# A change to a kernel

A Trainium2 kernel in raw Bass. Each change is traced through the code before it is run; then its result is given, and at the end why.

## The inputs

From the reference program:

~~~python
kernel_name = 'mk_conv_seq_d2_conv_nchw256_r2_99af2b'
~~~

The reference program's inputs, by name, type and shape:

~~~text
x: float32 [16, 128, 32, 32]
L0_conv_conv_w: float32 [128, 128]
L0_conv_bn_gamma: float32 [128]
L0_conv_bn_beta: float32 [128]
L0_conv_convW_w: float32 [128, 256, 3, 3]
L0_conv_convW_b: float32 [128]
L0_conv_bnW_gamma: float32 [128]
L0_conv_bnW_beta: float32 [128]
L1_conv_W: float32 [128, 128]
L1_conv_b: float32 [128]
~~~

## The kernel

This version passes the check below. Lines that stand in the diff are not repeated here, as marked.

~~~python
# ... lines 1 to 7 stand in the diff
    ACT = mybir.ActivationFunctionType
    IMAGES, CH, H, W = x.shape
    PIX = H * W
    HALF = PIX // 2
    BANDS = 4
    BAND = PIX // BANDS
    BANK = 512
    BH, BW = H // 2, W // 2
    TAPS = 9
    PITCH = W + 1
    SPLIT = (H + 2) * PITCH + 1
    COLS = H * PITCH + 1
    ROWS = H + 1
    EPS = 1e-5
# ... lines 22 to 29 stand in the diff
    with ctx:
        def sb(name, shape, dt=fp32):
            return ctx.enter_context(nc.sbuf_tensor(name, shape, dt))
        def sem(name):
            return ctx.enter_context(nc.semaphore(name))
        def at(ap, off, dims):
            return bass.AP(ap.tensor, ap.offset + off, [list(ap.ap[0])] + [list(d) for d in dims])
        y = sb("y", [CH, (IMAGES * ROWS + 1) * W])
        z = sb("z", [CH, IMAGES, PIX])
        x_hi = [sb(f"x_hi{k}", [CH, SPLIT], fp32r) for k in range(2)]
        x_lo = [sb(f"x_lo{k}", [CH, SPLIT], fp32r) for k in range(2)]
        r_hi = [sb(f"r_hi{k}", [CH, SPLIT], fp32r) for k in range(2)]
        r_lo = [sb(f"r_lo{k}", [CH, SPLIT], fp32r) for k in range(2)]
        w3_hi = sb("w3_hi", [CH, 2 * TAPS * CH], fp32r)
        w3_lo = sb("w3_lo", [CH, 2 * TAPS * CH], fp32r)
        w1 = sb("w1", [CH, CH])
        w2 = sb("w2", [CH, CH])
        sorted_cols = sb("sorted_cols", [CH, 3 * COLS])
        col_lo, col_mid, col_hi = (sorted_cols[:, k * COLS:(k + 1) * COLS] for k in range(3))
        row_pairs = [sorted_cols[:, k * PIX:(k + 1) * PIX] for k in range(2)]
        odd_rows = [sorted_cols[:, 2 * PIX + k * HALF:2 * PIX + (k + 1) * HALF] for k in range(2)]
        W3_SLOTS = -(-2 * TAPS * CH // PIX)
        w3_raw = at(z[:, IMAGES - W3_SLOTS, :], 0, [[1, 2 * TAPS * CH]])
        syn = sb("syn", [CH, PIX])
        vec = sb("vec", [CH, 6])
        g1, b1, cb3, g3, b3, cb2 = (vec[:, k:k + 1] for k in range(6))
# ... lines 56 to 74 stand in the diff
        odd_kept = sem("odd_kept")
        rows_split = sem("rows_split")
        bands_made = sem("bands_made")
        dve_done = sem("dve_done")
        pool_passed = sem("pool_passed")
        act_passed = sem("act_passed")
        syn_half = sem("syn_half")
        w3_hi_set = sem("w3_hi_set")
        w3_ready = sem("w3_ready")
        sgn_ready = sem("sgn_ready")
        var1_ready = sem("var1_ready")
        sd1_ready = sem("sd1_ready")
        bn1_ready = sem("bn1_ready")
        bands_normed = sem("bands_normed")
        r_made = sem("r_made")
        x_hi_set = sem("x_hi_set")
        r_hi_set = sem("r_hi_set")
        x_split = sem("x_split")
        r_split = sem("r_split")
        conv_done = sem("conv_done")
        y_kept = sem("y_kept")
        shift_set = sem("shift_set")
        squares_summed = sem("squares_summed")
        med_made = sem("med_made")
        var3_ready = sem("var3_ready")
# ... lines 100 to 106 stand in the diff
        out_sent = sem("out_sent")
        def slot(n):
            return y[:, bass.ds(n * (ROWS * W) + W, PIX)]
        def zslot(n):
            return z[:, n, :] if isinstance(n, int) else z[:, bass.ds(n, 1), :].rearrange("p a q -> p (a q)")
        def inner(t):
            return at(t[:, :], PITCH + 1, [[PITCH, H], [1, W]])
        def rows(ap):
            return ap.rearrange("p (h w) -> p h w", w=W)
        def fl(t):
            return t.bitcast(fp32)
        def even_rows(ap):
            return at(ap, 0, [[2 * W, BH], [1, W]])
        def other_rows(ap):
            return at(ap, W, [[2 * W, BH], [1, W]])
# ... lines 122 to 131 stand in the diff
                    n = g * XQ + k
                    sp.dma_start(slot(n), x_img[:, bass.ds(n, 1), :]).then_inc(x_in[k], 16)
            with sp.Fori(0, IMAGES) as n:
                sp.wait_ge(out_ready, n + 1)
                sp.dma_start(out_img[:, bass.ds(n, 1), :], slot(n)).then_inc(out_sent, 16)
            sp.wait_ge(out_sent, 16 * IMAGES)
        @block.gpsimd
        def _(pool):
            G = nc.gpsimd
# ... lines 141 to 146 stand in the diff
                G.memset(at(f, 2 * PITCH, [[PITCH, H - 1]]), 0.0)
                G.memset(f[:, (H + 1) * PITCH:SPLIT], 0.0)
# ... lines 149 to 156 stand in the diff
                analyse_columns(n, n % 2)
            pool.wait_ge(w3_ready, 2)
            with pool.Fori(2, PAIRS) as p:
                for k in range(2):
                    analyse_columns(p * 2 + k, k)
            def prepare(n, k):
                passed(bands_normed, n + 1)
                zb = zslot(n)
                a_h = at(zb, 0, [[BAND, 2], [1, BAND]])
                v_d = at(zb, HALF, [[BAND, 2], [1, BAND]])
                G.tensor_tensor(at(syn[:, :], 0, [[HALF, 2], [2, BAND]]), a_h, v_d, ALU.add)
                G.tensor_tensor(at(syn[:, :], 1, [[HALF, 2], [2, BAND]]), a_h, v_d, ALU.subtract).then_inc(syn_half, 1)
                passed(syn_half, n - 1)
                low, high = rows(syn[:, 0:HALF]), rows(syn[:, HALF:PIX])
                G.tensor_tensor(even_rows(zb), low, high, ALU.add)
                G.tensor_tensor(other_rows(zb), low, high, ALU.subtract).then_inc(r_made, 1)
                passed(x_hi_set, n + 1)
                G.tensor_tensor(inner(x_lo[k]), rows(slot(n)), fl(inner(x_hi[k])), ALU.subtract).then_inc(x_split, 1)
                passed(r_hi_set, n + 1)
                G.tensor_tensor(inner(r_lo[k]), rows(zslot(n)), fl(inner(r_hi[k])), ALU.subtract).then_inc(r_split, 1)
            pool.wait_ge(r_made, 2)
            pool.wait_ge(x_split, 2)
            pool.wait_ge(r_split, 2)
# ... lines 180 to 188 stand in the diff
                return ps[:, k, b * BANK:(b + 1) * BANK]
            def through_w1(n):
                pe.wait_ge(x_in[n % XQ], 16 * (n // XQ + 1))
                if n >= 2:
                    pe.wait_ge(rows_split, n - 1)
                for b in range(2):
                    mm = nc.tensor.matmul(banks(one_ps, n % 2, b), w1[:, :], slot(n)[:, b * BANK:(b + 1) * BANK],
# ... lines 196 to 219 stand in the diff
                if n == LEAD:
# ... lines 221 to 262 stand in the diff
                for k in range(2):
                    pe.wait_ge(out_ready, p * 2 + k - 1)
# ... lines 265 to 274 stand in the diff
                nc.scalar.activation(inner(x_hi[k]), rows(slot(n)), ACT.Identity).then_inc(x_hi_set, 1)
            def split_w3(half):
                c = half * TAPS * CH
                nc.scalar.activation(w3_hi[:, c:c + TAPS * CH], w3_raw[:, c:c + TAPS * CH], ACT.Identity).then_inc(w3_hi_set, 1)
            def keep_odd(n, k):
                act.wait_ge(z_made, n + 1)
                nc.scalar.activation(rows(odd_rows[k]), other_rows(one_ps[:, k, :]), ACT.Identity).then_inc(odd_kept, 1)
            keep_odd(0, 0)
            keep_odd(1, 1)
# ... lines 284 to 293 stand in the diff
                    act.wait_ge(rows_split, p * 2 + k - 1)
                    keep_odd(p * 2 + k, k)
            def norm_bands(n):
                zb = zslot(n)
                for b in range(BANDS):
                    ins = nc.scalar.activation(zb[:, b * BAND:(b + 1) * BAND], zb[:, b * BAND:(b + 1) * BAND],
                                               ACT.Relu, bias=bn1[:, 5, b:b + 1], scale=bn1[:, 4, b:b + 1])
                ins.then_inc(bands_normed, 1)
            def split_r(n, k):
                act.wait_ge(r_made, n + 1)
                act.sem_inc(act_passed, 1)
                nc.scalar.activation(inner(r_hi[k]), rows(zslot(n)), ACT.Identity).then_inc(r_hi_set, 1)
            act.wait_ge(var1_ready, 1)
            nc.scalar.sqrt(bn1[:, 1, :], bn1[:, 0, :]).then_inc(sd1_ready, 1)
            act.wait_ge(bn1_ready, 1)
            norm_bands(0)
# ... lines 310 to 323 stand in the diff
                    nc.scalar.mul(neg_shift[:, :], y_sum[:, 0:1], -1.0 / PIX).then_inc(shift_set, 1)
                    act.wait_ge(shift_set, 1)
                square_y(conv_ps[:, k, :], y_sq[:, bass.ds(n, 1)])
                split_r(n + 2, k)
# ... lines 328 to 353 stand in the diff
            def after(base, back=0):
                dve.wait_ge(dve_done, base + (count[0] - back))
            def step(ins):
                count[0] += 1
                ins.then_inc(dve_done, 1)
            def chain(*args, op):
                step(op(*args))
                after(0)
# ... lines 362 to 370 stand in the diff
                for b in range(BANDS):
                    ins = V.bn_stats(stats1[:, b, bass.ds(p, 1), :].rearrange("c a s -> c (a s)"),
                                     at(two, b * BAND, [[PIX, 2], [1, BAND]]))
                return ins
            for n in range(2):
                analyse_rows(n, n)
            for n in range(2):
                dve.wait_ge(x_hi_set, n + 1)
                V.tensor_tensor(inner(x_lo[n]), rows(slot(n)), fl(inner(x_hi[n])), ALU.subtract).then_inc(x_split, 1)
            for n in range(2):
                dve.wait_ge(bands_made, n + 1)
                analyse_rows(n + 2, n)
                c = (1 - n) * TAPS * CH
                dve.wait_ge(w3_hi_set, n + 1)
                V.tensor_tensor(w3_lo[:, c:c + TAPS * CH], w3_raw[:, c:c + TAPS * CH], fl(w3_hi[:, c:c + TAPS * CH]),
                                ALU.subtract).then_inc(w3_ready, 1)
            band_stats(0)
            with dve.Fori(2, PAIRS) as p:
                for k in range(2):
                    n = p * 2 + k
# ... lines 391 to 397 stand in the diff
            after(0)
            for b in range(BANDS):
                step(V.bn_aggr(mv1[:, b, :], stats1[:, b, :, :].rearrange("c a s -> c (a s)")))
            after(0)
            V.tensor_scalar(bn1[:, 0, :], mv1[:, :, 1], EPS, None, ALU.add).then_inc(var1_ready, 1)
            def newton(out_r, t, v, s):
                chain(out_r, s, op=V.reciprocal)
                chain(t, out_r, out_r, ALU.mult, op=V.tensor_tensor)
                chain(t, t, v, ALU.mult, op=V.tensor_tensor)
                chain(t, t, -0.5, 1.5, ALU.mult, ALU.add, op=V.tensor_scalar)
                chain(out_r, out_r, t, ALU.mult, op=V.tensor_tensor)
            dve.wait_ge(var1_ready, 1)
            dve.wait_ge(sd1_ready, 1)
            newton(bn1[:, 2, :], bn1[:, 3, :], bn1[:, 0, :], bn1[:, 1, :])
            chain(bn1[:, 4, :], bn1[:, 2, :], g1, 0.5, ALU.mult, ALU.mult, op=V.tensor_scalar)
            chain(bn1[:, 3, :], mv1[:, :, 0], bn1[:, 4, :], ALU.mult, op=V.tensor_tensor)
            chain(bn1[:, 2, 0:1], b1, 0.5, None, ALU.mult, op=V.tensor_scalar)
            V.tensor_scalar(bn1[:, 5, :], bn1[:, 3, :], -1.0, bn1[:, 2, 0:1], ALU.mult, ALU.add).then_inc(bn1_ready, 1)
            for t in (col_lo, col_mid, col_hi):
                step(V.memset(at(t, 0, [[PITCH, H + 1]]), LOW))
            def prepare(n, k):
                zb = zslot(n)
                a_h = at(zb, 0, [[BAND, 2], [1, BAND]])
                v_d = at(zb, HALF, [[BAND, 2], [1, BAND]])
                dve.wait_ge(bands_normed, n + 1)
                step(V.tensor_tensor(at(syn[:, :], 0, [[HALF, 2], [2, BAND]]), a_h, v_d, ALU.add))
                step(V.tensor_tensor(at(syn[:, :], 1, [[HALF, 2], [2, BAND]]), a_h, v_d, ALU.subtract))
                after(0)
                low, high = rows(syn[:, 0:HALF]), rows(syn[:, HALF:PIX])
                step(V.tensor_tensor(even_rows(zb), low, high, ALU.add))
                V.tensor_tensor(other_rows(zb), low, high, ALU.subtract).then_inc(r_made, 1)
                dve.wait_ge(r_hi_set, n + 1)
                V.tensor_tensor(inner(r_lo[k]), rows(zb), fl(inner(r_hi[k])), ALU.subtract).then_inc(r_split, 1)
            for n in range(2):
                prepare(n, n)
            after(0)
            def median(n, base, kept, pair0=0, pairs=BH):
                r0, nr = 2 * pair0, 2 * pairs
                top = y[:, bass.ds(n * (ROWS * W) + r0 * W, (nr + 2) * W)]
                res = z[:, bass.ds(n, 1), :].rearrange("p a q -> p (a q)")
                dve.wait_ge(y_kept, kept)
                even = at(top, W, [[2 * W, pairs], [1, W]])
                odd = at(top, 2 * W, [[2 * W, pairs], [1, W]])
                third = at(top, 0, [[2 * W, pairs], [3 * W, 2], [1, W]])
                def sorted_rows(off):
                    return at(tmp1, off, [[W, pairs], [1, W]])
                def twice(off):
                    return at(tmp1, off, [[W, pairs], [0, 2], [1, W]])
                def cols(t):
                    return at(t, r0 * PITCH + 1, [[2 * PITCH, pairs], [PITCH, 2], [1, W]])
                step(V.tensor_tensor(sorted_rows(0), even, odd, ALU.min))
                step(V.tensor_tensor(sorted_rows(HALF), even, odd, ALU.max))
                after(base, 1)
                step(V.tensor_tensor(cols(col_mid), twice(0), third, ALU.max))
                step(V.tensor_tensor(cols(col_lo), twice(0), third, ALU.min))
                after(base, 2)
                step(V.tensor_tensor(cols(col_hi), twice(HALF), third, ALU.max))
                after(base, 2)
                step(V.tensor_tensor(cols(col_mid), twice(HALF), cols(col_mid), ALU.min))
                def pair(t, k):
                    return at(t, r0 * PITCH + 1 + k, [[PITCH, nr], [2, BW]])
                def outer(t):
                    return at(t, r0 * PITCH, [[PITCH, nr], [2, BW], [3, 2]])
                def both(off):
                    return at(tmp1, off, [[BW, nr], [1, BW], [0, 2]])
                def padded(t):
                    return at(t, r0 * PITCH + 1, [[PITCH, nr], [2, BW], [1, 2]])
                def body(t):
                    return at(t, r0 * PITCH + 1, [[PITCH, nr], [1, W]])
                p1 = at(tmp1, 0, [[BW, nr], [1, BW]])
                p2 = at(tmp1, HALF, [[BW, nr], [1, BW]])
                dense3 = at(tmp2, 0, [[W, nr], [2, BW], [1, 2]])
                dense = at(tmp2, 0, [[W, nr], [1, W]])
                after(base, 1)
                step(V.tensor_tensor(p1, pair(col_lo, 0), pair(col_lo, 1), ALU.max))
                after(base, 1)
                step(V.tensor_tensor(p2, pair(col_hi, 0), pair(col_hi, 1), ALU.min))
                after(base, 1)
                step(V.tensor_tensor(dense3, both(0), outer(col_lo), ALU.max))
                after(base)
                step(V.tensor_tensor(padded(col_lo), both(HALF), outer(col_hi), ALU.min))
                after(base, 1)
                step(V.tensor_tensor(p1, pair(col_mid, 0), pair(col_mid, 1), ALU.min))
                after(base, 1)
                step(V.tensor_tensor(p2, pair(col_mid, 0), pair(col_mid, 1), ALU.max))
                after(base)
                step(V.tensor_tensor(padded(col_hi), both(HALF), outer(col_mid), ALU.min))
                after(base)
                step(V.tensor_tensor(padded(col_hi), both(0), padded(col_hi), ALU.max))
                step(V.tensor_tensor(body(col_mid), dense, body(col_lo), ALU.min))
                after(base)
                step(V.tensor_tensor(dense, dense, body(col_lo), ALU.max))
                after(base)
# ... lines 491 to 540 stand in the diff
    import numpy as np
    import concourse.bacc as bacc
    from concourse.bass_utils import run_bass_kernel_spmd
    nc = bacc.Bacc("TRN2", target_bir_lowering=False, num_devices=1)
    w3 = np.asarray(inputs["L0_conv_convW_w"])
    o, i = w3.shape[:2]
    half = i // 2
    w3_t = w3.reshape(o, 2, half, 9).transpose(2, 1, 3, 0).reshape(half, 18, o)
# ... lines 549 to 562 stand in the diff
    shape = arrays["x"].shape
    out = nc.dram_tensor("out", shape, mybir.dt.float32, kind="ExternalOutput").ap()
    wavelet_conv_median_kernel(nc, *aps, out)
    r = run_bass_kernel_spmd(nc, [arrays], core_ids=[0])
    return r.results[0]["out"]
~~~

## The check

Each version is built for the chip and then run in the instruction-level simulator with its race detector on. The run must end, and the outputs must be finite and agree with the reference within bounds. A version can fail by a data race, a semaphore race, a deadlock, NaN or inf, wrong values, a read of memory that it has not written, or a refusal by the build. The simulator fills memory that was never written with NaN and refuses most reads of bytes that still belong to an earlier tile.

## Change 1, to the kernel above

~~~diff
--- before.py
+++ after.py
@@ -1,7 +1,7 @@
 import concourse.bass as bass
 from concourse import mybir
 from contextlib import ExitStack
-def wavelet_conv_median_kernel(nc, x, w1_t, gamma1, beta1, w3_t, bias3, gamma3, beta3, w2_t, bias2, out):
+def wavelet_conv_median_kernel(nc, x, w1_t, w3_t, w2_t, vectors, out):
     fp32 = mybir.dt.float32
     fp32r = mybir.dt.float32r
     ALU = mybir.AluOpType
@@ -22,8 +22,15 @@
     LOW = -1.0e30
     XQ = 4
     PAIRS = IMAGES // 2
-    LEAD = 4
-    ACT_SHARE = 3
+    WARM_UP = 9
+    LEAD = 6
+    ACT_SHARE = 1
+    PIECES = {
+        IMAGES - 2: [(0, H // 2, 0), (H // 2, H // 2, 1)],
+        IMAGES - 1: [(0, H // 2, 2), (H // 2, H // 4, 3), (H // 2 + H // 4, H // 4, 0)],
+    }
+    WHOLE = IMAGES - 2
+    PARTS_ALL = WHOLE + sum(len(v) for v in PIECES.values())
     x_img = x.rearrange("n c h w -> c n (h w)")
     out_img = out.rearrange("n c h w -> c n (h w)")
     ctx = ExitStack()
@@ -56,19 +63,23 @@
         stats1 = sb("stats1", [CH, BANDS, PAIRS, 6])
         mv1 = sb("mv1", [CH, BANDS, 2])
         bn1 = sb("bn1", [CH, 6, BANDS])
-        y_sum = sb("y_sum", [CH, IMAGES + 1])
-        y_sq = sb("y_sq", [CH, IMAGES + 1])
+        y_sum = sb("y_sum", [CH, PARTS_ALL])
+        y_sq = sb("y_sq", [CH, PARTS_ALL])
         neg_shift = sb("neg_shift", [CH, 1])
         sgn = sb("sgn", [CH, 1])
-        bn3 = sb("bn3", [CH, 12])
+        abs_g3, neg_abs_g3, signed_b, beta_bias2 = (sb(n, [CH, 1]) for n in ("abs_g3", "neg_abs_g3", "signed_b", "beta_bias2"))
+        y_total, sq_total, mean3, off3, neg_off3, sq_eps3, var3, sd3, r3, newton3, scale3, neg_scale3, shift3, shift3_bias2, mid3 = (
+            sb(n, [CH, 1]) for n in ("y_total", "sq_total", "mean3", "off3", "neg_off3", "sq_eps3", "var3", "sd3", "r3",
+                                     "newton3", "scale3", "neg_scale3", "shift3", "shift3_bias2", "mid3"))
         conv_ps = ctx.enter_context(nc.psum_tensor("conv_ps", [CH, 2, PIX], fp32))
+        conv_banks = [conv_ps[:, b // 2, (b % 2) * BANK:(b % 2 + 1) * BANK] for b in range(4)]
         one_ps = ctx.enter_context(nc.psum_tensor("one_ps", [CH, 2, PIX], fp32))
         tmp1, tmp2 = one_ps[:, 0, :], one_ps[:, 1, :]
         x_in = [sem(f"x_in{k}") for k in range(XQ)]
         vec_in = sem("vec_in")
         w1_in = sem("w1_in")
         w2_in = sem("w2_in")
-        w3_in = sem("w3_in")
+        w3_in = [sem(f"w3_in{k}") for k in range(2)]
         pads_set = sem("pads_set")
         w1_halved = sem("w1_halved")
         z_made = sem("z_made")
@@ -100,7 +111,9 @@
         sd3_ready = sem("sd3_ready")
         bn3_ready = sem("bn3_ready")
         med_normed = sem("med_normed")
-        x1_made = sem("x1_made")
+        x1_by_act = sem("x1_by_act")
+        x1_by_pool = sem("x1_by_pool")
+        warm = sem("warm")
         med_ready = sem("med_ready")
         mix_done = sem("mix_done")
         out_ready = sem("out_ready")
@@ -122,10 +135,15 @@
         block = ctx.enter_context(nc.Block())
         @block.sync
         def _(sp):
-            sp.dma_start(slot(0), x_img[:, 0, :]).then_inc(x_in[0], 16)
             sp.dma_start(w1[:, :], w1_t).then_inc(w1_in, 16)
-            for n in range(1, XQ):
+            w3_cols = w3_t.rearrange("c t o -> c (t o)")
+            for n in range(XQ):
                 sp.dma_start(slot(n), x_img[:, n, :]).then_inc(x_in[n], 16)
+                if n in (1, 2):
+                    c = (2 - n) * TAPS * CH
+                    sp.dma_start(w3_raw[:, c:c + TAPS * CH], w3_cols[:, c:c + TAPS * CH]).then_inc(w3_in[n - 1], 16)
+            sp.dma_start(vec[:, :], vectors).then_inc(vec_in, 16)
+            sp.dma_start(w2[:, :], w2_t).then_inc(w2_in, 16)
             with sp.Fori(1, IMAGES // XQ) as g:
                 for k in range(XQ):
                     sp.wait_ge(x_in[k], g * 16)
@@ -141,6 +159,8 @@
             def passed(s, value):
                 pool.wait_ge(s, value)
                 pool.sem_inc(pool_passed, 1)
+            G.memset(fl(r_hi[0][:, :])[:, 0:BANK], 0.0).then_inc(warm, 1)
+            pool.wait_ge(warm, 1)
             for t in x_hi + x_lo + r_hi + r_lo:
                 f = fl(t[:, :])
                 G.memset(f[:, 0:PITCH + 1], 0.0)
@@ -149,8 +169,8 @@
             G.memset(at(y[:, :], 0, [[ROWS * W, IMAGES + 1], [1, W]]), LOW).then_inc(pads_set, 1)
             def analyse_columns(n, k):
                 passed(rows_split, n + 1)
-                even = at(row_pairs[k], 0, [[HALF, 2], [2, BAND]])
-                odd = at(row_pairs[k], 1, [[HALF, 2], [2, BAND]])
+                even = at(row_pairs[k], 0, [[HALF, 2], [1, BAND]])
+                odd = at(row_pairs[k], BAND, [[HALF, 2], [1, BAND]])
                 G.tensor_tensor(at(zslot(n), 0, [[BAND, 2], [1, BAND]]), even, odd, ALU.add)
                 G.tensor_tensor(at(zslot(n), HALF, [[BAND, 2], [1, BAND]]), even, odd, ALU.subtract).then_inc(bands_made, 1)
             for n in range(4):
@@ -180,9 +200,12 @@
             with pool.Fori(1, PAIRS) as p:
                 for k in range(2):
                     prepare(p * 2 + k, k)
+            pool.wait_ge(bn3_ready, 1)
             for n in range(IMAGES):
                 pool.wait_ge(med_normed, n + 1)
                 G.memset(at(zslot(n), 0, [[(H - 1) * W, 2], [W - 1, 2]]), 0.0).then_inc(med_ready, 1)
+                if n % 4 >= ACT_SHARE:
+                    G.tensor_scalar(slot(n), slot(n), scale3[:, :], shift3_bias2[:, :], ALU.mult, ALU.add).then_inc(x1_by_pool, 1)
         @block.tensor
         def _(pe):
             def banks(ps, k, b):
@@ -196,24 +219,29 @@
                                           start=True, stop=True)
                 mm.then_inc(z_made, 1)
             PARTS = ((w3_lo, 0), (w3_hi, 0), (w3_hi, 1))
-            def conv_tap(k, half, parts, tap, bs):
+            def both_banks(k):
+                return [(0, H // 2, 2 * k), (H // 2, H // 2, 2 * k + 1)]
+            def conv_tap(half, parts, tap, pieces):
                 dy, dx = tap // 3, tap % 3
                 col = (half * TAPS + tap) * CH
                 for i, (wt, part) in enumerate(PARTS):
-                    for b in bs:
-                        rhs = at(parts[part][:, :], (b * (H // 2) + dy) * PITCH + dx, [[PITCH, H // 2], [1, W]])
-                        mm = nc.tensor.matmul(banks(conv_ps, k, b), wt[:, col:col + CH], rhs,
+                    for row, nrows, bank in pieces:
+                        rhs = at(parts[part][:, :], (row + dy) * PITCH + dx, [[PITCH, nrows], [1, W]])
+                        mm = nc.tensor.matmul(conv_banks[bank][:, 0:nrows * W], wt[:, col:col + CH], rhs,
                                               start=half == 1 and tap == 0 and i == 0,
                                               stop=half == 0 and tap == TAPS - 1 and i == 2)
                 return mm
-            def conv_x(k, bs=(0, 1)):
+            def conv_x(k, pieces):
                 for tap in range(TAPS):
-                    conv_tap(k, 1, (x_hi[k], x_lo[k]), tap, bs)
-            def conv_r(k, bs=(0, 1)):
+                    conv_tap(1, (x_hi[k], x_lo[k]), tap, pieces)
+            def conv_r(k, pieces):
                 for tap in range(TAPS):
-                    mm = conv_tap(k, 0, (r_hi[k], r_lo[k]), tap, bs)
+                    mm = conv_tap(0, (r_hi[k], r_lo[k]), tap, pieces)
                 mm.then_inc(conv_done, 1)
             taps = [(n, tap) for n in range(2) for tap in range(TAPS)]
+            pe.wait_ge(warm, 1)
+            for _ in range(WARM_UP):
+                nc.tensor.matmul(conv_banks[0], r_hi[0][:, 0:CH], r_hi[0][:, 0:BANK], start=True, stop=True)
             pe.wait_ge(w1_halved, 1)
             for n in range(IMAGES):
                 through_w1(n)
@@ -221,42 +249,39 @@
                     pe.wait_ge(pads_set, 1)
                     pe.wait_ge(w3_ready, 1)
                     pe.wait_ge(x_split, 2)
-                if n >= LEAD:
+                if n >= LEAD and n % 2 == 0:
                     k, tap = taps.pop(0)
-                    conv_tap(k, 1, (x_hi[k], x_lo[k]), tap, (0, 1))
+                    conv_tap(1, (x_hi[k], x_lo[k]), tap, both_banks(k))
             for k, tap in taps:
-                conv_tap(k, 1, (x_hi[k], x_lo[k]), tap, (0, 1))
+                conv_tap(1, (x_hi[k], x_lo[k]), tap, both_banks(k))
             pe.wait_ge(w3_ready, 2)
             for k in range(2):
                 pe.wait_ge(r_split, k + 1)
-                conv_r(k)
-            with pe.Fori(1, PAIRS - 1) as p:
+                conv_r(k, both_banks(k))
+            with pe.Fori(1, WHOLE // 2) as p:
                 for k in range(2):
                     n = p * 2 + k
                     pe.wait_ge(squares_summed, n - 1)
                     pe.wait_ge(x_split, n + 1)
-                    conv_x(k)
+                    conv_x(k, both_banks(k))
                     pe.wait_ge(r_split, n + 1)
-                    conv_r(k)
-            n = IMAGES - 2
-            pe.wait_ge(squares_summed, n - 1)
-            pe.wait_ge(x_split, n + 1)
-            conv_x(0)
-            pe.wait_ge(r_split, n + 1)
-            conv_r(0)
-            pe.wait_ge(squares_summed, n)
-            pe.wait_ge(x_split, n + 2)
-            pe.wait_ge(r_split, n + 2)
-            for b in range(2):
-                conv_x(1, (b,))
-                conv_r(1, (b,))
+                    conv_r(k, both_banks(k))
+            for n in range(WHOLE, IMAGES):
+                pe.wait_ge(squares_summed, n - 1)
+                pe.wait_ge(x_split, n + 1)
+                pe.wait_ge(r_split, n + 1)
+                for piece in PIECES[n]:
+                    if n == IMAGES - 1 and piece[2] == 0:
+                        pe.wait_ge(squares_summed, WHOLE + 1)
+                    conv_x(n % 2, [piece])
+                    conv_r(n % 2, [piece])
             def mix(n, k):
                 pe.wait_ge(med_ready, n + 1)
                 for b in range(2):
                     mm = nc.tensor.matmul(banks(conv_ps, k, b), w2[:, :], zslot(n)[:, b * BANK:(b + 1) * BANK], start=True, stop=True)
                 mm.then_inc(mix_done, 1)
             pe.wait_ge(w2_in, 16)
-            pe.wait_ge(squares_summed, IMAGES + 1)
+            pe.wait_ge(squares_summed, PARTS_ALL)
             for n in range(2):
                 mix(n, n)
             with pe.Fori(1, PAIRS) as p:
@@ -265,10 +290,6 @@
                     mix(p * 2 + k, k)
         @block.scalar
         def _(act):
-            act.dma_start(w3_raw, w3_t.rearrange("c t o -> c (t o)")).then_inc(w3_in, 16)
-            for k, v in enumerate((gamma1, beta1, bias3, gamma3, beta3, bias2)):
-                act.dma_start(vec[:, k:k + 1], v.rearrange("(c a) -> c a", a=1)).then_inc(vec_in, 16)
-            act.dma_start(w2[:, :], w2_t).then_inc(w2_in, 16)
             act.wait_ge(w1_in, 16)
             nc.scalar.mul(w1[:, :], w1[:, :], 0.5).then_inc(w1_halved, 1)
             def split_x(n, k):
@@ -284,10 +305,10 @@
             act.wait_ge(pads_set, 1)
             for n in range(2):
                 split_x(n, n)
-            act.wait_ge(w3_in, 16)
             for n in range(2):
                 act.wait_ge(rows_split, n + 1)
                 keep_odd(n + 2, n)
+                act.wait_ge(w3_in[n], 16)
                 split_w3(1 - n)
             with act.Fori(2, PAIRS) as p:
                 for k in range(2):
@@ -310,14 +331,14 @@
             split_r(0, 0)
             norm_bands(1)
             split_r(1, 1)
-            def keep_y(k, count, dst, src, s):
+            def keep_y(count, dst, src, s):
                 act.wait_ge(conv_done, count)
                 nc.scalar.activation(dst, src, ACT.Identity, scale=sgn[:, :], accum_out=s).then_inc(y_kept, 1)
             def square_y(src, s):
                 nc.scalar.activation(src, src, ACT.Square, bias=neg_shift[:, :], scale=sgn[:, :], accum_out=s).then_inc(squares_summed, 1)
             def image(n, k, first=False):
                 norm_bands(n + 2)
-                keep_y(k, n + 1, slot(n), conv_ps[:, k, :], y_sum[:, bass.ds(n, 1)])
+                keep_y(n + 1, slot(n), conv_ps[:, k, :], y_sum[:, bass.ds(n, 1)])
                 split_x(n + 2, k)
                 if first:
                     act.wait_ge(y_kept, 1)
@@ -328,26 +349,26 @@
             act.wait_ge(sgn_ready, 1)
             image(0, 0, True)
             image(1, 1)
-            with act.Fori(1, PAIRS - 1) as p:
+            with act.Fori(1, WHOLE // 2) as p:
                 for k in range(2):
                     image(p * 2 + k, k)
-            n = IMAGES - 2
-            keep_y(0, n + 1, slot(n), conv_ps[:, 0, :], y_sum[:, n:n + 1])
-            square_y(conv_ps[:, 0, :], y_sq[:, n:n + 1])
-            for b in range(2):
-                half = slice(b * BANK, (b + 1) * BANK)
-                keep_y(1, n + 2 + b, slot(n + 1)[:, half], conv_ps[:, 1, half], y_sum[:, n + 1 + b:n + 2 + b])
-                square_y(conv_ps[:, 1, half], y_sq[:, n + 1 + b:n + 2 + b])
+            part = WHOLE
+            for n in range(WHOLE, IMAGES):
+                for row, nrows, bank in PIECES[n]:
+                    src = conv_banks[bank][:, 0:nrows * W]
+                    keep_y(part + 1, slot(n)[:, row * W:(row + nrows) * W], src, y_sum[:, part:part + 1])
+                    square_y(src, y_sq[:, part:part + 1])
+                    part += 1
             act.wait_ge(var3_ready, 1)
-            nc.scalar.sqrt(bn3[:, 1:2], bn3[:, 0:1]).then_inc(sd3_ready, 1)
+            nc.scalar.sqrt(sd3[:, :], var3[:, :]).then_inc(sd3_ready, 1)
             act.wait_ge(bn3_ready, 1)
             with act.Fori(0, IMAGES // 4) as g:
                 for k in range(4):
                     n = g * 4 + k
                     act.wait_ge(med_made, n + 1)
-                    nc.scalar.activation(zslot(n), zslot(n), ACT.Relu, bias=bn3[:, 7:8], scale=bn3[:, 5:6]).then_inc(med_normed, 1)
+                    nc.scalar.activation(zslot(n), zslot(n), ACT.Relu, bias=shift3[:, :], scale=scale3[:, :]).then_inc(med_normed, 1)
                     if k < ACT_SHARE:
-                        nc.scalar.activation(slot(n), slot(n), ACT.Identity, bias=bn3[:, 10:11], scale=bn3[:, 5:6]).then_inc(x1_made, 1)
+                        nc.scalar.activation(slot(n), slot(n), ACT.Identity, bias=shift3_bias2[:, :], scale=scale3[:, :]).then_inc(x1_by_act, 1)
         @block.vector
         def _(dve):
             count = [0]
@@ -362,9 +383,11 @@
             V = nc.vector
             def analyse_rows(n, k):
                 dve.wait_ge(odd_kept, n + 1)
-                even = even_rows(one_ps[:, k, :])
-                V.tensor_tensor(rows(row_pairs[k][:, 0:HALF]), even, rows(odd_rows[k]), ALU.add)
-                V.tensor_tensor(rows(row_pairs[k][:, HALF:PIX]), even, rows(odd_rows[k]), ALU.subtract).then_inc(rows_split, 1)
+                even = at(one_ps[:, k, :], 0, [[2 * W, BH], [2, BW], [1, 2]])
+                odd = at(odd_rows[k], 0, [[W, BH], [2, BW], [1, 2]])
+                for off, op in ((0, ALU.add), (HALF, ALU.subtract)):
+                    ins = V.tensor_tensor(at(row_pairs[k], off, [[BW, BH], [1, BW], [BAND, 2]]), even, odd, op)
+                ins.then_inc(rows_split, 1)
             def band_stats(p):
                 dve.wait_ge(bands_made, 2 * p + 2)
                 two = z[:, bass.ds(2 * p, 2), :].rearrange("c a q -> c (a q)")
@@ -391,7 +414,7 @@
                     dve.wait_ge(bands_made, n - 1)
                     analyse_rows(n, k)
                 band_stats(p - 1)
-            dve.wait_ge(vec_in, 16 * 6)
+            dve.wait_ge(vec_in, 16)
             chain(sgn[:, :], g3, 0.0, None, ALU.is_lt, op=V.tensor_scalar)
             V.tensor_scalar(sgn[:, :], sgn[:, :], -2.0, 1.0, ALU.mult, ALU.add).then_inc(sgn_ready, 1)
             step(band_stats(PAIRS - 1))
@@ -491,50 +514,69 @@
                 step(V.tensor_tensor(dense, dense, body(col_hi), ALU.min))
                 after(base)
                 return V.tensor_tensor(at(res, r0 * W, [[W, nr], [1, W]]), dense, body(col_mid), ALU.max)
+            dve.wait_ge(sgn_ready, 1)
+            step(V.tensor_tensor(abs_g3[:, :], g3, sgn[:, :], ALU.mult))
+            step(V.tensor_scalar(neg_abs_g3[:, :], g3, sgn[:, :], -1.0, ALU.mult, ALU.mult))
+            step(V.tensor_tensor(signed_b[:, :], cb3, sgn[:, :], ALU.mult))
+            step(V.tensor_tensor(beta_bias2[:, :], b3, cb2, ALU.add))
             MED_STEPS = 17
             dve.wait_ge(pads_set, 1)
             start = count[0]
-            with dve.Fori(0, IMAGES - 1) as n:
+            with dve.Fori(0, WHOLE) as n:
                 count[0] = 0
                 median(n, n * MED_STEPS + start, n + 1).then_inc(med_made, 1)
                 assert count[0] == MED_STEPS
                 dve.wait_ge(med_made, n + 1)
-            count[0] = start + MED_STEPS * (IMAGES - 1)
-            last = IMAGES - 1
-            TOP = BH // 2 - 1
-            step(median(last, 0, last + 1, 0, TOP))
+            count[0] = start + MED_STEPS * WHOLE
+            def by_pieces(n, first_part):
+                found, done = [], 0
+                for i, (row, nrows, _) in enumerate(PIECES[n]):
+                    upto = BH if row + nrows == H else (row + nrows) // 2 - 1
+                    found.append((n, done, upto - done, first_part + i + 1))
+                    done = upto
+                return found
+            todo = by_pieces(IMAGES - 2, WHOLE) + by_pieces(IMAGES - 1, WHOLE + len(PIECES[IMAGES - 2]))
+            for n, pair0, pairs, parts in todo[:-1]:
+                ins = median(n, 0, parts, pair0, pairs)
+                if pair0 + pairs == BH:
+                    ins.then_inc(med_made, 1)
+                    dve.wait_ge(med_made, n + 1)
+                else:
+                    step(ins)
+                    after(0)
+            dve.wait_ge(squares_summed, PARTS_ALL)
+            N = IMAGES * PIX
+            step(V.reduce_sum(y_total[:, :], y_sum[:, :], axis=mybir.AxisListType.X))
+            step(V.reduce_sum(sq_total[:, :], y_sq[:, :], axis=mybir.AxisListType.X))
+            after(0, 1)
+            step(V.tensor_scalar(off3[:, :], y_total[:, :], 1.0 / N, neg_shift[:, :], ALU.mult, ALU.add))
+            step(V.tensor_scalar(neg_off3[:, :], y_total[:, :], -1.0 / N, neg_shift[:, :], ALU.mult, ALU.subtract))
+            after(0, 2)
+            step(V.tensor_scalar(sq_eps3[:, :], sq_total[:, :], 1.0 / N, EPS, ALU.mult, ALU.add))
+            step(V.tensor_scalar(mean3[:, :], y_total[:, :], 1.0 / N, None, ALU.mult))
+            after(0, 1)
+            V.scalar_tensor_tensor(var3[:, :], off3[:, :], neg_off3[:, :], sq_eps3[:, :], ALU.mult, ALU.add).then_inc(var3_ready, 1)
             after(0)
-            dve.wait_ge(squares_summed, IMAGES + 1)
-            step(V.reduce_sum(bn3[:, 2:3], y_sum[:, :], axis=mybir.AxisListType.X))
-            chain(bn3[:, 3:4], y_sq[:, :], mybir.AxisListType.X, op=V.reduce_sum)
-            N = IMAGES * PIX
-            chain(bn3[:, 2:3], bn3[:, 2:3], 1.0 / N, None, ALU.mult, op=V.tensor_scalar)
-            chain(bn3[:, 4:5], bn3[:, 2:3], neg_shift[:, :], ALU.add, op=V.tensor_tensor)
-            chain(bn3[:, 4:5], bn3[:, 4:5], bn3[:, 4:5], ALU.mult, op=V.tensor_tensor)
-            chain(bn3[:, 3:4], bn3[:, 3:4], 1.0 / N, EPS, ALU.mult, ALU.add, op=V.tensor_scalar)
-            V.tensor_tensor(bn3[:, 0:1], bn3[:, 3:4], bn3[:, 4:5], ALU.subtract).then_inc(var3_ready, 1)
+            chain(mid3[:, :], mean3[:, :], signed_b[:, :], signed_b[:, :], ALU.add, ALU.subtract, op=V.tensor_scalar)
+            dve.wait_ge(sd3_ready, 1)
+            chain(r3[:, :], sd3[:, :], op=V.reciprocal)
             dve.wait_ge(var3_ready, 1)
-            chain(bn3[:, 8:9], g3, sgn[:, :], ALU.mult, op=V.tensor_tensor)
-            chain(bn3[:, 9:10], cb3, sgn[:, :], ALU.mult, op=V.tensor_tensor)
-            chain(bn3[:, 6:7], bn3[:, 2:3], bn3[:, 9:10], ALU.add, op=V.tensor_tensor)
-            chain(bn3[:, 6:7], bn3[:, 9:10], bn3[:, 6:7], ALU.subtract, op=V.tensor_tensor)
-            dve.wait_ge(sd3_ready, 1)
-            newton(bn3[:, 3:4], bn3[:, 4:5], bn3[:, 0:1], bn3[:, 1:2])
-            chain(bn3[:, 5:6], bn3[:, 3:4], bn3[:, 8:9], ALU.mult, op=V.tensor_tensor)
-            chain(bn3[:, 6:7], bn3[:, 6:7], bn3[:, 5:6], ALU.mult, op=V.tensor_tensor)
-            chain(bn3[:, 7:8], bn3[:, 6:7], b3, ALU.add, op=V.tensor_tensor)
-            V.tensor_tensor(bn3[:, 10:11], bn3[:, 7:8], cb2, ALU.add).then_inc(bn3_ready, 1)
-            median(last, 0, last + 2, TOP, BH - TOP).then_inc(med_made, 1)
-            dve.wait_ge(bn3_ready, 1)
-            start = count[0]
+            chain(newton3[:, :], r3[:, :], r3[:, :], var3[:, :], ALU.mult, ALU.mult, op=V.scalar_tensor_tensor)
+            chain(newton3[:, :], newton3[:, :], -0.5, 1.5, ALU.mult, ALU.add, op=V.tensor_scalar)
+            step(V.scalar_tensor_tensor(neg_scale3[:, :], r3[:, :], neg_abs_g3[:, :], newton3[:, :], ALU.mult, ALU.mult))
+            step(V.scalar_tensor_tensor(scale3[:, :], r3[:, :], abs_g3[:, :], newton3[:, :], ALU.mult, ALU.mult))
+            after(0, 1)
+            step(V.scalar_tensor_tensor(shift3[:, :], mid3[:, :], neg_scale3[:, :], b3, ALU.mult, ALU.add))
+            V.scalar_tensor_tensor(shift3_bias2[:, :], mid3[:, :], neg_scale3[:, :], beta_bias2[:, :], ALU.mult, ALU.add).then_inc(bn3_ready, 1)
+            n, pair0, pairs, parts = todo[-1]
+            median(n, 0, parts, pair0, pairs).then_inc(med_made, 1)
             with dve.Fori(0, IMAGES // 4) as g:
                 for k in range(4):
                     n = g * 4 + k
-                    if k >= ACT_SHARE:
-                        V.tensor_scalar(slot(n), slot(n), bn3[:, 5:6], bn3[:, 10:11], ALU.mult, ALU.add).then_inc(dve_done, 1)
-                        dve.wait_ge(dve_done, g * (4 - ACT_SHARE) + (start + 1 + k - ACT_SHARE))
+                    if k < ACT_SHARE:
+                        dve.wait_ge(x1_by_act, g * ACT_SHARE + (k + 1))
                     else:
-                        dve.wait_ge(x1_made, g * ACT_SHARE + (k + 1))
+                        dve.wait_ge(x1_by_pool, g * (4 - ACT_SHARE) + (k + 1 - ACT_SHARE))
                     dve.wait_ge(mix_done, n + 1)
                     V.scalar_tensor_tensor(slot(n), slot(n), cb2, conv_ps[:, k % 2, :], ALU.max, ALU.add).then_inc(out_ready, 1)
 def kernel(**inputs):
@@ -549,14 +591,10 @@
     arrays = {
         "x": inputs["x"],
         "w1_t": np.asarray(inputs["L0_conv_conv_w"]).T,
-        "gamma1": inputs["L0_conv_bn_gamma"],
-        "beta1": inputs["L0_conv_bn_beta"],
         "w3_t": w3_t,
-        "bias3": inputs["L0_conv_convW_b"],
-        "gamma3": inputs["L0_conv_bnW_gamma"],
-        "beta3": inputs["L0_conv_bnW_beta"],
         "w2_t": np.asarray(inputs["L1_conv_W"]).T,
-        "bias2": inputs["L1_conv_b"],
+        "vectors": np.stack([np.asarray(inputs[k]) for k in (
+            "L0_conv_bn_gamma", "L0_conv_bn_beta", "L0_conv_convW_b", "L0_conv_bnW_gamma", "L0_conv_bnW_beta", "L1_conv_b")], axis=1),
     }
     arrays = {k: np.ascontiguousarray(v) for k, v in arrays.items()}
     aps = [nc.dram_tensor(k, v.shape, mybir.dt.from_np(v.dtype), kind="ExternalInput").ap() for k, v in arrays.items()]
~~~

### Trace

1. Hunks in order.
- Signature: five vectors become one DRAM tensor `vectors`.
- Constants: `WARM_UP = 9`, `LEAD = 6`, `ACT_SHARE = 1`, `PIECES`, `PARTS_ALL`.
- Buffers: `y_sum` and `y_sq` widen by columns, `bn3` splits into [CH, 1] tensors, `conv_banks` names four PSUM banks.
- Semaphores: two `w3_in`, `x1_by_act`, `x1_by_pool`, `warm`.
- Sync: all loads move onto this queue.
- Pool: warm memset on `r_hi[0]`, unit-step column analysis, a share of the x1 work.
- Tensor: warm-up matmuls, piecewise convolution.
- Scalar: per-half w3 waits, piecewise y.
- Vector: de-interleaving row analysis, piecewise median, rewritten statistics, final waits.
- Host: `vectors` is stacked with axis=1.

2. Loads. The stack gives [channels, 6] in the order gamma1, beta1, bias3, gamma3, beta3, bias2, matching `g1, b1, cb3, g3, b3, cb2`. One DMA makes 16, and `dve.wait_ge(vec_in, 16)` matches. At n=1, c is the half-1 offset and signals `w3_in[0]`. At n=2, c=0 signals `w3_in[1]`. ACT waits `w3_in[0]` before `split_w3(1)` and `w3_in[1]` before `split_w3(0)`. Sources and waits agree.

3. Row analysis, taking H=W=32: PIX=1024, HALF=512, BAND=256, BH=BW=16. The source walks h, w pair, parity. The destination offset is parity*256 + 16h + w, covering 512 elements once for each operation. Pool reads even at 0 and 512, and odd at 256 and 768, with unit step. The four bands keep their former order. The increment sits on the later DVE instruction, and the Trainium skill describes that engine's queue as strict FIFO. This closes.

4. Tensor prelude. `through_w1(6)` waits `rows_split` for 5, then the queue waits for `w3_ready` 1. That signal needs image 2 analysed and half 1 split, neither of which needs work behind this wait. `taps` pops at even n, and the remaining entries run after the loop. No cycle appears.

5. The warm-up. Which bytes are used, and by whom? Pool issues `G.memset(fl(r_hi[0][:, :])[:, 0:BANK], 0.0).then_inc(warm, 1)`, then waits for `warm` itself. PE waits `warm` and issues nine matmuls reading `r_hi[0][:, 0:CH]` and `r_hi[0][:, 0:BANK]`, columns 0..511. The first read therefore finds written data.

6. What does Pool write next? Its loop `for t in x_hi + x_lo + r_hi + r_lo` reaches `r_hi[0]` as the fifth tensor. It issues `G.memset(f[:, 0:PITCH + 1], 0.0)`, columns 0..33, then `at(f, 2 * PITCH, [[PITCH, H - 1]])`, columns 66, 99, 132 and on. Those up to 511 overlap the moving operand of every warm-up matmul, and columns below 128 overlap the stationary operand too.

7. Does anything order these writes after the PE reads? `warm` goes from Pool to both engines, so it orders the first memset before the reads and before the later memsets. The nine matmuls carry no increment. Pool's next waits before the pad writes are none: `passed(rows_split, n + 1)` comes after the whole pad loop. In the other direction, PE first waits `pads_set` at n=6, after the warm-up. So pad memsets and warm-up reads are unordered both ways.

8. Could the bytes escape because both values are zero? The two writes store the same value, so the numbers do not suffer, but overlapping accesses remain unordered. The Trainium skill's overview says the engines are independent and that unsynchronised concurrent access to the same memory is a hazard. Timing gives no shelter either: nine 512-column matmuls start once the warm signal arrives, while Pool does sixteen small memsets for four tensors and then touches `r_hi[0]`. An access-level detector has a write-after-read pair here.

9. Warm output goes to `conv_banks[0]`, rewritten later by PE with `start`. The Trainium skill states that matmuls complete in program order, so that part is safe. ACT first reads the bank after `conv_done`.

10. Conv pieces. Let WHOLE=IMAGES-2. Image WHOLE waits `squares_summed` WHOLE-1, so image WHOLE-2 has left banks 0 and 1. The last image waits for WHOLE, so banks 2 and 3 are free. Its final quarter on bank 0 waits WHOLE+1, the square of the first piece. PARTS_ALL is WHOLE+5, equal to ACT's trips and the buffer widths. `conv_done` is met as `part + 1` each time.

11. Median pieces. Image IMAGES-2 uses pairs 0..6 at `y_kept` WHOLE+1, reading down to row 14 of kept rows 0..15, then pairs 7..15 at WHOLE+2. The last image uses 0..6 at WHOLE+3, 7..10 at WHOLE+4 (rows to 22, kept to 23), and 11..15 at WHOLE+5. Halo rows are written before each read.

12. Statistics. After the two reductions, `after(0, 1)` covers `y_total`. With count two higher, `after(0, 2)` covers `sq_total`. Before `var3`, six steps with back 1 cover `sq_eps3` and both offsets; `mean3` is covered by the following `after(0)`. off3 times neg_off3 is minus the squared offset, so the variance is right. `mid3` is the plus mean and pairs with the negative scale: signs agree.

13. Final loop. Pool waits `bn3_ready` and `med_normed` before reading `scale3` and rewriting `slot(n)`. ACT finishes n=0,4,... and Pool finishes three per group; DVE waits g+1, or 3g+1..3g+3. For g=0 these are 1 and 1,2,3; a middle g=2 gives 3 and 7,8,9, and the last group follows the same ratio. All of Pool's operands are in SBUF, as the skill requires. The counts close.

14. Weighing. The rewritten arithmetic and piece hand-offs close by named waits. The open item is Pool's pad memsets on `r_hi[0]` against the nine PE warm-up reads, with no signal from PE back to Pool. It is met near the start on every schedule. The forecast is a data race report; the residual doubt is whether the detector counts this write-after-read pair.

Verdict before the run: it fails with a data race (chance of passing: 17 in 100).

### Result

The version failed with a data race.

~~~text
RaceCondition: Single-core race (core 0)
WRITE(r_hi0) without proper synchronization with prior op READ(r_hi0) which is PE instruction #9, but this WRITE is only synchronized with PE instructions through #0.
Prior Instruction I-403 :  PE Matmult out=[dt.float32@conv_ps_set:[[2048, 128], [1, 512]]] in=[dt.float32r@r_hi0_set:[[1123, 128], [1, 512]], dt.float32r@r_hi0_set:[[1123, 128], [1, 128]]] start_tensor_calc=True stop_tensor_calc=True tile_size=(128, 128) tile_position=(0, 0) 
Current Instruction I-174 :  PL Memset out=[dt.float32@r_hi0_set:[[1123, 128], [1, 34]]] mode=Const constant=0 
~~~

## Trying a fix

Steps 6 and 7 found this fault: current I-174, Pool's 34-column memset of `r_hi0`, meets prior I-403, PE instruction #9, a 512-column warm-up matmul. The write is synchronized only through PE #0. Pool needs a completion signal from the last warm-up matmul.

~~~diff
--- before.py
+++ after.py
@@ -163,4 +163,6 @@
             pool.wait_ge(warm, 1)
             for t in x_hi + x_lo + r_hi + r_lo:
+                if t is r_hi[0]:
+                    pool.wait_ge(warm, 2)
                 f = fl(t[:, :])
                 G.memset(f[:, 0:PITCH + 1], 0.0)
@@ -242,5 +244,6 @@
             pe.wait_ge(warm, 1)
             for _ in range(WARM_UP):
-                nc.tensor.matmul(conv_banks[0], r_hi[0][:, 0:CH], r_hi[0][:, 0:BANK], start=True, stop=True)
+                mm = nc.tensor.matmul(conv_banks[0], r_hi[0][:, 0:CH], r_hi[0][:, 0:BANK], start=True, stop=True)
+            mm.then_inc(warm, 1)
             pe.wait_ge(w1_halved, 1)
             for n in range(IMAGES):
~~~

The ninth matmul raises `warm` to 2, and Pool waits for 2 before its first pad write to `r_hi[0]`. PE increments only after seeing Pool's increment, so both waits for 1 stay safe. PE needs nothing from Pool between its wait and its increment, so no cycle forms. The remaining risk is a later fault in the rewritten statistics or pieces that this early stop hid; their printed waits appear to close. Chance of passing: 82 in 100.

The patched version passed the check.

The pass confirms the signal from PE back to Pool: the write that raced now follows all nine reads, which cures the fault, though the patched version was not run on a chip. It gives up the overlap of the warm-up with the pad writes from `r_hi[0]` on and with `pads_set`. Pool's kept wait for 1 is redundant beside the wait for 2. A separate zero buffer for the warm-up, if SBUF has room for one, would keep the overlap.

## Why change 1 failed

The deciding rule, from the message, is that one engine's write must be ordered after another engine's prior overlapping read, whatever value it stores. In the earlier passing kernel no warm-up read existed, and PE waited for `pads_set` before its convolution reads.

By the code, a chip's results would not be harmed: the overlapping writes put zero over zero, and later convolution matmuls overwrite the warm-up result with `start`. No chip run is shown.

The trace in hindsight. The verdict before the run was right, and by the real cause: steps 6 and 7 found the pad memsets and the missing signal from PE to Pool.

Step 8 is false in "sixteen small memsets for four tensors": the loop body has three memsets per tensor, so twelve precede those of `r_hi[0]`. Step 1 is false in "five vectors become one DRAM tensor": the old signature has six, as step 2 lists them. The race depends on neither count.

The result settles the doubt in step 14: the detector does count a write after a read even when both values are zero. The patched version keeps the piecewise, statistics and x1 code, which its simulator run accepted.

To carry over. When warm-up work borrows a buffer that another engine is still initialising, check that each overlapping write is ordered either before the read or after it. For a write that comes later, that takes a wait, direct or through other engines, on the completion of the read. Equal values may spare the result but not the race check.
